# A change to a kernel

A Trainium2 kernel in raw Bass. Each change is traced through the code before it is run; then its result is given, and at the end why.

## The inputs

From the reference program:

~~~python
kernel_name = 'mk_adaln_d1_jaxref_r8_e43f67'
~~~

The reference program's inputs, by name, type and shape:

~~~text
L0_attn_x: float32 [2, 1024, 128]
L0_attn_W_q: float32 [128, 128]
L0_attn_b_q: float32 [128]
L0_attn_W_k: float32 [128, 128]
L0_attn_b_k: float32 [128]
L0_attn_W_v: float32 [128, 128]
L0_attn_b_v: float32 [128]
L0_attn_W_o: float32 [128, 128]
L0_attn_b_o: float32 [128]
L0_ffn_gate_w: float32 [16, 128]
L0_ffn_Wg: float32 [16, 256, 128]
L0_ffn_Wu: float32 [16, 256, 128]
L0_ffn_Wd: float32 [16, 128, 256]
L0_ffn_Ws_g: float32 [256, 128]
L0_ffn_Ws_u: float32 [256, 128]
L0_ffn_Ws_d: float32 [128, 256]
L0_c: float32 [2, 128]
L0_wmod: float32 [128, 768]
~~~

## The kernel

This version passes the check below. Parts that the changes do not touch are left out, as marked.

~~~python
from contextlib import ExitStack
import concourse.bass as bass
from concourse import mybir
P = 128
B, N, D = 2, 1024, 128
H = 16
E, F = 16, 256
CAP = 2 * N // E
FT = F // P
TILES = B * N // P
TPB = N // P
GT = 4
GROUPS = TILES // GT
GPB = GROUPS // B
GN = GT * P
HALF = N // 2
QUARTERS = HALF // P
ROUNDS = CAP // 8
ROWS = 2 * B * E
UNITS = 2 * B
WCOLS = 3 * FT * P
PAIRS = E // 2
PRODUCTS = PAIRS // 2 + 1
WSLOTS = 4
XSLOTS = 2 * UNITS
AHEAD = 6
LN_EPS = 1e-5
# ... lines 28 to 30 left out
ALU = mybir.AluOpType
ACT = mybir.ActivationFunctionType
AX_X = mybir.AxisListType.X
EARLY = {"c": (0, B), "bq": (B, B + 1), "eps": (B + 1, B + 2), "wmod": (B + 2, B + 2 + 6 * D)}
ATTN = {"wq": (0, 128), "wk": (128, 256), "wv": (256, 384), "wo": (384, 512), "bv": (512, 640),
        "bo": (640, 768), "gate": (768, 784)}
CONST = {"ident": (0, 128), "flip": (128, 256), "blocks": (256, 384), "heads": (384, 400),
         "dec": (400, 408), "epsdec": (408, 416)}
MOD_SA, MOD_CA, MOD_GA, MOD_SB, MOD_CB, MOD_GB = range(6)
def adaln_moe_block(nc, x, early, attn, bk_row, const, iota, wexp, out):
    xhat_rows = [nc.dram_tensor(f"xhat_rows{b}", [N, D], F32, kind="Internal").ap() for b in range(B)]
    base_rows = [nc.dram_tensor(f"base_rows{b}", [N, D], F32, kind="Internal").ap() for b in range(B)]
# ... lines 43 to 45 left out
    with ctx:
        def sb(name, shape, dt=F32):
            return ctx.enter_context(nc.sbuf_tensor(name, shape, dt))
        def sem(name):
            return ctx.enter_context(nc.semaphore(name))
        x_sb = sb("x_sb", [P, TILES, D])
        xg = sb("xg", [P, TILES, D])
        early_sb = sb("early_sb", [P, EARLY["wmod"][1]])
        attn_sb = sb("attn_sb", [P, ATTN["gate"][1]])
# ... lines 55 to 61 left out
        ones = sb("ones", [P, GN])
# ... lines 63 to 76 left out
        ga_diag = sb("ga_diag", [P, B, P])
        gb_diag = sb("gb_diag", [P, B, P])
        gb_row = sb("gb_row", [P, B, D])
        wo_gated = sb("wo_gated", [P, B, D])
        bo_gated = sb("bo_gated", [P, B, D])
# ... lines 82 to 89 left out
        qT = sb("qT", [P, TILES, P])
# ... lines 91 to 94 left out
        kv_heads = sb("kv_heads", [P, B, D + H])
        den = sb("den", [P, 2, GT, H])
        rden = sb("rden", [P, 2, GT, H])
        att = sb("att", [P, 2, GT, D])
        attT = sb("attT", [P, 2, GT, P])
        top = sb("top", [P, TILES])
        shifted = sb("shifted", [P, TILES, E])
# ... lines 102 to 131 left out
        y_sb = sb("y_sb", [P, TILES, D])
        def col(t, table, name):
            a, b = table[name]
            return t[:, a:b]
        def group(t, g):
            return t[:, g * GT:(g + 1) * GT, :]
        def tiled(p, width=P):
            return p.rearrange("p (t q) -> p t q", q=width)
        ident, flip = col(const_sb, CONST, "ident"), col(const_sb, CONST, "flip")
        blocks, heads = col(const_sb, CONST, "blocks"), col(const_sb, CONST, "heads")
        dec, epsdec = col(const_sb, CONST, "dec"), col(const_sb, CONST, "epsdec")
        eps_col = col(early_sb, EARLY, "eps")
        wmod_at = EARLY["wmod"][0]
        def modulation(j, b):
            return mod[:, j * B + b:j * B + b + 1]
        def gate_col(which, b):
            return gates[:, which, b:b + 1]
        psum = ctx.enter_context(nc.psum_tensor("psum", [P, 8 * GN], F32))
        def banks(i, n=1):
            return psum[:, i * GN:(i + n) * GN]
        q_ps, k_ps, v_ps = banks(0), banks(1), banks(2)
        kv_ps = (banks(3), banks(0))
        t_ps = (banks(4), banks(5))
        attT_ps = banks(5)
        route_ps = (banks(4), banks(6), banks(7), banks(4))
        o_ps = (banks(6, 2), banks(1, 2))
        y_ps = (banks(3), banks(0))
        mod_ps, ga_ps, warm_ps = banks(6), banks(7), banks(3)
        gb_ps, scoresT_ps = banks(5), banks(4)
        def norm_ps(n):
            return t_ps[n % 2] if n < GROUPS else route_ps[n - GROUPS]
        acc = (banks(0), banks(3), banks(5), banks(4))
        room = (banks(1), banks(2), banks(6), banks(7))
        hid_ps = room
        merge_ps = room[3]
        gu_ps, xeT_ps, eo_ps = room[0:2], room[2], room[3]
        x_in = [sem(f"x_in{g}") for g in range(GROUPS)]
        early_in, attn_in, const_in, bk_in = sem("early_in"), sem("attn_in"), sem("const_in"), sem("bk_in")
        bk_steps = sem("bk_steps")
        iota_in, shared_in = sem("iota_in"), sem("shared_in")
        w_in = [sem(f"w_in{n}") for n in range(WSLOTS)]
        rows_out, base_out = sem("rows_out"), sem("base_out")
        rows_in = [sem(f"rows_in{n}") for n in range(XSLOTS)]
        scattered = [sem(f"scattered{b}") for b in range(B)]
        base_in = [sem(f"base_in{g}") for g in range(GROUPS)]
        y_out = sem("y_out")
        ones_set = sem("ones_set")
        exp_c_done, silu_steps = sem("exp_c_done"), sem("silu_steps")
        mod_mm, ga_mm, mod_steps, gate_steps = sem("mod_mm"), sem("ga_mm"), sem("mod_steps"), sem("gate_steps")
        gadiag_done, gated_done = sem("gadiag_done"), sem("gated_done")
        gbdiag_done, gb_mm, gbrow_done = sem("gbdiag_done"), sem("gb_mm"), sem("gbrow_done")
        xg_done = sem("xg_done")
# ... lines 184 to 186 left out
        xhat_dve, xhat_pool = sem("xhat_dve"), sem("xhat_pool")
        xT_mm, hT_done = sem("xT_mm"), sem("hT_done")
        q_mm, k_mm, v_mm, kv_mm = sem("q_mm"), sem("k_mm"), sem("v_mm"), sem("kv_mm")
        q_done, k_done, v_done = sem("q_done"), sem("k_done"), sem("v_done")
        ksum_done, kvfull_done, kv_done = sem("ksum_done"), sem("kvfull_done"), sem("kv_done")
        o_mm, den_done, rden_done, att_done = sem("o_mm"), sem("den_done"), sem("rden_done"), sem("att_done")
        attT_mm, attT_done = sem("attT_mm"), sem("attT_done")
        y_mm, x1_done = sem("y_mm"), sem("x1_done")
        logit_mm = sem("logit_mm")
        top_done, shift_done, expd_done = sem("top_done"), sem("shift_done"), sem("expd_done")
# ... lines 197 to 208 left out
        MOD_COPIED, MOD_SCALES = 1, 3
        LISTED, MERGED = 1, 8
        BE = B * E
        def halves_b(g):
            return (xhat_act, (g + 1) * GT // 2) if g < GROUPS - 1 else (xhat_dve, (GROUPS + 1) * GT // 2)
        def number(p):
            k, odd = p
            return k * 2 + odd
        def before(p):
            k, odd = p
            return (k, 0) if odd else (k - 1, 1)
        def after(p):
            k, odd = p
            return (k + 1, 0) if odd else (k, 1)
        def x_slot(p, u):
            return p[1] * UNITS + u
        def w_slot(p, u):
            return p[1] * 2 + u // B
        FIRST, LAST = (0, 0), (PAIRS // 2 - 1, 1)
        def same(p, q):
            return isinstance(p[0], int) and p == q
        def by_product(p, u):
            return u >= B and (p[1] == 1 or same(p, FIRST))
        def products_before(p):
            return 0 if same(p, FIRST) else p[0] + 1
        def scatters_before(p, u):
            k, odd = p
            return u // B if same(p, FIRST) else k * 3 + odd * 2 + u // B - 1
        def all_steps(engine, step):
            for u in range(UNITS):
                step(FIRST, u)
            for u in range(UNITS - 1):
                step(after(FIRST), u)
            with engine.Fori(0, PAIRS // 2 - 1) as k:
                step((k, 1), UNITS - 1)
                for u in range(UNITS):
                    step((k + 1, 0), u)
                for u in range(UNITS - 1):
                    step((k + 1, 1), u)
            step(LAST, UNITS - 1)
        block = ctx.enter_context(nc.Block())
        @block.sync
        def _(sp):
            sp.dma_start(group(x_sb, 0), group(x_v, 0)).then_inc(x_in[0], 16)
            sp.dma_start(early_sb[:, :], early).then_inc(early_in, 16)
            sp.dma_start(bk_sb[:, :], bk_row).then_inc(bk_in, 16)
            sp.dma_start(group(x_sb, 1), group(x_v, 1)).then_inc(x_in[1], 16)
            sp.dma_start(const_sb[:, :], const).then_inc(const_in, 16)
            sp.dma_start(attn_sb[:, :], attn).then_inc(attn_in, 16)
            for g in range(2, GROUPS):
                sp.dma_start(group(x_sb, g), group(x_v, g)).then_inc(x_in[g], 16)
            sp.dma_start(wshared[:, :], wexp[E, :, :]).then_inc(shared_in, 16)
            sp.dma_start(iota_sb[:, :], iota).then_inc(iota_in, 16)
            for n in range(WSLOTS):
                sp.dma_start(wring[:, n, :], wexp[n, :, :]).then_inc(w_in[n], 16)
            for g in range(GROUPS):
                rows = slice((g % GPB) * GN, (g % GPB + 1) * GN)
                sp.wait_ge(x1_done, g + 1)
                sp.dma_start(base_rows[g // GPB][rows, :].rearrange("(t p) d -> p t d", p=P), group(xg, g)).then_inc(base_out, 16)
                sp.wait_ge(*halves_b(g))
                sp.wait_ge(xhat_pool, (GROUPS + g + 1) * GT // 2)
                sp.dma_start(xhat_rows[g // GPB][rows, :].rearrange("(t p) d -> p t d", p=P), group(xhat, g)).then_inc(rows_out, 16)
            with sp.Fori(1, PAIRS // 2) as k:
                for n in range(WSLOTS):
                    sp.wait_ge(eo_mm, (k - 1) * 2 * UNITS + B * (n + 1))
                    sp.dma_start(wring[:, n, :], wexp[bass.ds(k * WSLOTS + n, 1), :, :].rearrange("a p n -> p (a n)")).then_inc(w_in[n], 16)
            for g in range(GROUPS):
                if g % GPB == 0:
                    sp.wait_ge(scattered[g // GPB], 16 * (E - PRODUCTS))
                rows = slice((g % GPB) * GN, (g % GPB + 1) * GN)
                sp.dma_start(group(base_sb, g), base_rows[g // GPB][rows, :].rearrange("(t p) d -> p t d", p=P)).then_inc(base_in[g], 16)
            for g in range(GROUPS):
                sp.wait_ge(y_done, g + 1)
                sp.dma_start(group(out_v, g), group(y_sb, g)).then_inc(y_out, 16)
            sp.wait_ge(y_out, 16 * GROUPS)
        @block.gpsimd
        def _(pool):
            def normalise(n, src):
                g = n % GROUPS
                pool.wait_ge(minus_mean_done, n + 1)
                pool.wait_ge(rstd_done, n + 1)
                if n >= GROUPS:
                    pool.wait_ge(xT_mm, g + 1)
                for t in range(GT // 2):
                    m = n * GT + t
                    pool.tensor_scalar(xhat[:, g * GT + t, :], src[:, g * GT + t, :], minus_mean[:, m:m + 1], rstd[:, m:m + 1],
                                       op0=ALU.add, op1=ALU.mult).then_inc(xhat_pool, 1)
            normalise(0, x_sb)
            pool.wait_ge(bk_in, 16)
            pool.tensor_scalar(bk_high[:, :], bk_sb[:, 0:D], 1.0, 0.0, op0=ALU.mult, op1=ALU.add).then_inc(bk_steps, 1)
            pool.tensor_scalar(bk_self[:, :], bk_sb[:, 0:D], bk_sb[:, D + 1:D + 2], 0.0, op0=ALU.mult, op1=ALU.add).then_inc(bk_steps, 1)
            pool.wait_ge(bk_steps, 1)
            pool.tensor_scalar(bk_rest[:, :], bk_high[:, :].bitcast(F32), bk_sb[:, D:D + 1], 0.0, op0=ALU.mult, op1=ALU.add)\
                .then_inc(bk_steps, 1)
            pool.wait_ge(bk_steps, 3)
            pool.tensor_tensor(bk_parts[:, :], bk_self[:, :], bk_rest[:, :], op=ALU.add).then_inc(bk_steps, 1)
            for n in range(1, GROUPS):
                normalise(n, x_sb)
            pool.wait_ge(gated_done, 2)
            for g in range(GROUPS):
                pool.tensor_tensor(group(xg, g), group(x_sb, g),
                                   bo_gated[:, g // GPB:g // GPB + 1, :].to_broadcast([P, GT, D]),
                                   op=ALU.add).then_inc(xg_done, 1)
            pool.wait_ge(gate_steps, 4)
            for b in range(B):
                pool.tensor_scalar(gb_diag[:, b, :], ident, gate_col(1, b), 0.0, op0=ALU.mult, op1=ALU.add).then_inc(gbdiag_done, 1)
            for n in range(GROUPS, 2 * GROUPS):
                normalise(n, xg)
            for c in range(GROUPS):
                for f in range(FT):
# ... lines 319 to 323 left out
                    pool.tensor_tensor(hid_s[:, c % 2, f, :], gelu_s[:, c % 2, f, :], up_s[:, c % 2, f, :],
                                       op=ALU.mult).then_inc(shid_done, 1)
            def expert_batch(n):
                return n // B, n % B
            def gather(n):
                e, b = expert_batch(n)
                if n >= XSLOTS:
                    pool.wait_ge(xeT_mm, n - XSLOTS + 1)
                pool.indirect_dma_start(
                    out=xe[:, n % XSLOTS, :], out_offset=None, in_=xhat_rows[b],
                    in_offset=bass.IndirectOffsetOnAxis(ap=chosen_row[:, e, b:b + 1], axis=0)).then_inc(rows_in[n % XSLOTS], 16)
            def scatter(p, u):
                e, b = number(p) * 2 + u // B, u % B
                if scatters_before(p, u):
                    pool.wait_ge(scattered[b], 16 * scatters_before(p, u))
                pool.wait_ge(weighed_done, scatters_before(p, u) * B + b + 1)
                pool.indirect_dma_start(
                    out=base_rows[b], out_offset=bass.IndirectOffsetOnAxis(ap=chosen_row[:, e, b:b + 1], axis=0),
                    in_=weighed[:, u // B, b, :], in_offset=None, compute_op=ALU.add).then_inc(scattered[b], 16)
            pool.wait_ge(rows_out, 16 * GROUPS)
            pool.wait_ge(base_out, 16 * GROUPS)
# ... lines 345 to 353 left out
        def _(act):
            act.wait_ge(early_in, 16)
            act.activation(exp_c[:, :], col(early_sb, EARLY, "c"), ACT.Exp, scale=-1.0).then_inc(exp_c_done, 1)
            def norm_std(n):
                act.wait_ge(moments_done, (n + 1) * GT)
                act.activation(std[:, n * GT:(n + 1) * GT], moments[:, n * GT:(n + 1) * GT, 1], ACT.Sqrt,
                               bias=eps_col).then_inc(std_done, 1)
            def normalise_b(g):
                n = GROUPS + g
                act.wait_ge(shift_b_done, g + 1)
                act.wait_ge(xT_mm, g + 1)
                for t in range(GT // 2, GT):
                    m = n * GT + t
                    act.activation(xhat[:, g * GT + t, :], xg[:, g * GT + t, :], ACT.Identity, scale=rstd[:, m:m + 1],
                                   bias=shift_b[:, g * GT + t:g * GT + t + 1]).then_inc(xhat_act, 1)
            def modulated(n, scale, shift):
                g = n % GROUPS
                act.wait_ge(xT_mm, n + 1)
                act.activation(group(hT, g), tiled(norm_ps(n)), ACT.Identity, scale=scale[:, g // GPB:g // GPB + 1],
                               bias=modulation(shift, g // GPB)).then_inc(hT_done, 1)
            def modulated_a(g):
                if g == 0:
                    act.wait_ge(mod_steps, MOD_SCALES)
                modulated(g, scale_a, MOD_SA)
            def query(g):
                act.wait_ge(q_mm, g + 1)
                act.activation(group(qT, g), tiled(q_ps), ACT.Relu, bias=col(early_sb, EARLY, "bq")).then_inc(q_done, 1)
            def key(g):
                act.wait_ge(k_mm, g + 1)
                if g >= 2:
                    act.wait_ge(kv_mm, g - 1)
                act.activation(k_sb[:, g % 2, :, :], tiled(k_ps), ACT.Relu).then_inc(k_done, 1)
            norm_std(0)
            norm_std(1)
            modulated_a(0)
            norm_std(2)
            modulated_a(1)
            norm_std(3)
            for g in range(GROUPS):
                query(g)
                key(g)
                if g + 2 < GROUPS:
                    modulated_a(g + 2)
            def attention_out(g):
                act.wait_ge(attT_mm, g + 1)
                if g >= 2:
                    act.wait_ge(y_mm, g - 1)
                act.activation(attT[:, g % 2, :, :], tiled(attT_ps), ACT.Copy).then_inc(attT_done, 1)
            def modulated_b(g):
                modulated(GROUPS + g, scale_b, MOD_SB)
            attention_out(0)
            attention_out(1)
            norm_std(GROUPS)
            attention_out(2)
            normalise_b(0)
            modulated_b(0)
            norm_std(GROUPS + 1)
            normalise_b(1)
            attention_out(3)
            modulated_b(1)
            norm_std(GROUPS + 2)
            normalise_b(2)
            norm_std(GROUPS + 3)
            modulated_b(2)
            modulated_b(GROUPS - 1)
            for b in range(B):
                act.wait_ge(shift_done, (b + 1) * GPB)
                at = slice(b * TPB, (b + 1) * TPB)
                act.activation(expd[:, at, :], shifted[:, at, :], ACT.Exp).then_inc(expd_done, 1)
            act.wait_ge(gb_mm, 1)
            act.activation(gb_row[:, :, :], tiled(gb_ps[:, 0:B * D]), ACT.Copy).then_inc(gbrow_done, 1)
            for c in range(GROUPS):
                for f in range(FT):
                    n = c * FT + f + 1
                    act.wait_ge(sg_mm, n)
                    if c >= 2:
                        act.wait_ge(shid_done, n - 2 * FT)
                    act.activation(gelu_s[:, c % 2, f, :], hid_ps[f], ACT.Gelu).then_inc(sgelu_done, 1)
                    act.wait_ge(su_mm, n)
                    act.activation(up_s[:, c % 2, f, :], hid_ps[FT + f], ACT.Copy).then_inc(sup_done, 1)
            def evacuate_x(p, u):
                b = u % B
                act.wait_ge(xeT_mm, number(p) * UNITS + u + 1)
                act.activation(xeT[:, u, :], xeT_ps[:, u * P:(u + 1) * P], ACT.Identity,
                               scale=scale_b[:, b:b + 1], bias=modulation(MOD_SB, b)).then_inc(xeT_done, 1)
            def gelu(p, u):
                act.wait_ge(gu_mm, number(p) * UNITS + u + 1)
                act.activation(gelu_e[:, u, :, :], tiled(gu_ps[u % 2][:, 0:F]), ACT.Gelu).then_inc(gelu_done, 1)
            def high_part(p, u):
                b = u % B
                act.wait_ge(eo_mm, number(p) * UNITS + u + 1)
                if not same(p, FIRST):
                    act.wait_ge(back_mm, (products_before(p) - 1) * B + b + 1)
                act.activation(eo_hi[:, b, :], eo_ps[:, 0:D], ACT.Copy,
                               scale=chosen_w[:, bass.ds(number(p) * 2 + 1, 1), b]).then_inc(hi_done, 1)
                act.activation(eo_full[:, b, :], eo_ps[:, 0:D], ACT.Copy,
                               scale=chosen_w[:, bass.ds(number(p) * 2 + 1, 1), b]).then_inc(hi_done, 1)
            def step(p, u):
                if u + 1 < UNITS:
                    evacuate_x(p, u + 1)
                elif not same(p, LAST):
                    evacuate_x(after(p), 0)
                gelu(p, u)
                if u == UNITS - 1:
                    if by_product(p, u - 1):
                        high_part(p, u - 1)
                elif u == 0 and not same(p, FIRST) and by_product(before(p), UNITS - 1):
                    high_part(before(p), UNITS - 1)
            def gate_moe(g):
                act.wait_ge(back_mm, B * (PRODUCTS - 1) + g // GPB + 1)
                act.activation(moeT[:, g, :], acc[g], ACT.Copy, scale=gate_col(1, g // GPB)).then_inc(moe_act, 1)
            act.wait_ge(merge_steps, MERGED)
            evacuate_x(FIRST, 0)
# ... lines 467 to 471 left out
        def _(dve):
            dve.memset(ones[:, :], 1.0).then_inc(ones_set, 1)
            dve.wait_ge(ones_set, 1)
            dve.tensor_copy(ones_two[:, :], ones[0:2, 0:P]).then_inc(ones_set, 1)
            def norm_stats(n, src):
                g = n % GROUPS
                for t in range(GT):
                    dve.bn_stats(stats[:, n * GT + t, :], src[:, g * GT + t, :]).then_inc(stats_done, 1)
                for t in range(GT):
                    dve.wait_ge(stats_done, n * GT + t + 1)
                    dve.bn_aggr(moments[:, n * GT + t, :], stats[:, n * GT + t, :]).then_inc(moments_done, 1)
            def norm_factors(n):
                at = slice(n * GT, (n + 1) * GT)
                dve.wait_ge(moments_done, (n + 1) * GT)
                dve.tensor_scalar_mul(minus_mean[:, at], moments[:, at, 0], -1.0).then_inc(minus_mean_done, 1)
                dve.wait_ge(std_done, n + 1)
                dve.reciprocal(rstd[:, at], std[:, at]).then_inc(rstd_done, 1)
                dve.wait_ge(rstd_done, n + 1)
            def normalise(n, src):
                g = n % GROUPS
                norm_factors(n)
                if n >= GROUPS:
                    dve.wait_ge(xT_mm, g + 1)
                for t in range(GT // 2, GT):
                    m = n * GT + t
                    dve.tensor_scalar(xhat[:, g * GT + t, :], src[:, g * GT + t, :], minus_mean[:, m:m + 1], rstd[:, m:m + 1],
                                      op0=ALU.add, op1=ALU.mult).then_inc(xhat_dve, 1)
            def norm_factors_b(g):
                at = slice((GROUPS + g) * GT, (GROUPS + g + 1) * GT)
                norm_factors(GROUPS + g)
                dve.tensor_tensor(shift_b[:, g * GT:(g + 1) * GT], minus_mean[:, at], rstd[:, at], op=ALU.mult)\
                    .then_inc(shift_b_done, 1)
            dve.wait_ge(x_in[0], 16)
# ... lines 505 to 509 left out
            dve.wait_ge(silu_steps, 2)
            dve.tensor_tensor(silu_c[:, :], col(early_sb, EARLY, "c"), sig_c[:, :], op=ALU.mult).then_inc(silu_steps, 1)
            normalise(0, x_sb)
            dve.wait_ge(x_in[1], 16)
# ... lines 514 to 526 left out
            raw = mod[:, :].rearrange("p (j b) -> p j b", b=B)[:, MOD_GA:MOD_GB + 1:MOD_GB - MOD_GA, :]
            dve.tensor_scalar(gate_sign[:, :, :], raw, 0.0, 2.0, op0=ALU.is_ge, op1=ALU.mult).then_inc(gate_steps, 1)
            dve.tensor_scalar(gate_turned[:, :, :], raw, -1.0, 0.25, op0=ALU.mult, op1=ALU.max).then_inc(gate_steps, 1)
            dve.wait_ge(gate_steps, 2)
            dve.scalar_tensor_tensor(gate_size[:, :, :], raw, 0.25, gate_turned[:, :, :], op0=ALU.max, op1=ALU.max)\
                .then_inc(gate_steps, 1)
            dve.wait_ge(gate_steps, 3)
            dve.scalar_tensor_tensor(gates[:, :, :], gate_sign[:, :, :], -1.0, gate_size[:, :, :], op0=ALU.add, op1=ALU.mult)\
                .then_inc(gate_steps, 1)
            dve.wait_ge(gate_steps, 4)
            dve.wait_ge(const_in, 16)
            for b in range(B):
                dve.tensor_scalar_mul(ga_diag[:, b, :], ident, gate_col(0, b)).then_inc(gadiag_done, 1)
            def heads_of(b):
                dve.wait_ge(kv_mm, (b + 1) * GPB)
                dve.tensor_copy(ksum[:, b:b + 1], kv_ps[b][:, D:D + 1]).then_inc(ksum_done, 1)
                dve.wait_ge(ksum_done, b + 1)
                dve.scalar_tensor_tensor(kv_full[:, b, :], col(attn_sb, ATTN, "bv"), ksum[:, b:b + 1],
                                         kv_ps[b][:, 0:D], op0=ALU.mult, op1=ALU.add).then_inc(kvfull_done, 1)
                dve.tensor_scalar_mul(kv_heads[:, b, D:D + H], heads, ksum[:, b:b + 1]).then_inc(kv_done, 1)
                dve.wait_ge(kvfull_done, b + 1)
                dve.tensor_tensor(kv_heads[:, b, 0:D], kv_full[:, b, :], blocks, op=ALU.mult).then_inc(kv_done, 1)
            for g in range(GROUPS):
                if g >= 2:
                    dve.wait_ge(kv_mm, g - 1)
                dec_g = dec[:, (g % GPB) * GT:(g % GPB + 1) * GT].unsqueeze(2)
                dve.tensor_copy(v_sb[:, g % 2, :, D:D + 1], dec_g).then_inc(v_done, 1)
                dve.wait_ge(v_mm, g + 1)
                dve.tensor_tensor(v_sb[:, g % 2, :, 0:D], tiled(v_ps), dec_g.to_broadcast([P, GT, D]),
                                  op=ALU.mult).then_inc(v_done, 1)
                if g == 1:
                    dve.wait_ge(ga_mm, 1)
                    dve.wait_ge(attn_in, 16)
                    for name, gated in (("wo", wo_gated), ("bo", bo_gated)):
                        dve.tensor_tensor(gated[:, :, :], tiled(ga_ps[:, 0:B * D]),
                                          col(attn_sb, ATTN, name).unsqueeze(1).to_broadcast([P, B, D]),
                                          op=ALU.mult).then_inc(gated_done, 1)
                if g == GPB:
                    heads_of(0)
            def divide(g):
                s = g % 2
                dve.wait_ge(o_mm, g + 1)
                if g >= 2:
                    dve.wait_ge(attT_mm, g - 1)
                eps_g = epsdec[:, (g % GPB) * GT:(g % GPB + 1) * GT]
                o = tiled(o_ps[s], 256)
                dve.tensor_tensor(den[:, s, :, :], o[:, :, D:D + H], eps_g.unsqueeze(2).to_broadcast([P, GT, H]),
                                  op=ALU.add).then_inc(den_done, 1)
                dve.wait_ge(den_done, g + 1)
                dve.reciprocal(rden[:, s, :, :], den[:, s, :, :]).then_inc(rden_done, 1)
                dve.wait_ge(rden_done, g + 1)
                dve.tensor_tensor(att[:, s, :, :].rearrange("p t (h k) -> p t h k", h=H),
                                  o[:, :, 0:D].rearrange("p t (h k) -> p t h k", h=H),
                                  rden[:, s, :, :].unsqueeze(3).to_broadcast([P, GT, H, D // H]),
                                  op=ALU.mult).then_inc(att_done, 1)
            def residual(g):
                dve.wait_ge(y_mm, g + 1)
                dve.wait_ge(xg_done, g + 1)
                dve.tensor_tensor(group(xg, g), group(xg, g), tiled(y_ps[g % 2]), op=ALU.add).then_inc(x1_done, 1)
                dve.wait_ge(x1_done, g + 1)
            def soften_in(g):
                at = slice(g * GT, (g + 1) * GT)
                logits = tiled(route_ps[g][:, 0:GT * E], E)
                dve.wait_ge(logit_mm, g + 1)
                dve.tensor_reduce(top[:, at], logits, axis=AX_X, op=ALU.max).then_inc(top_done, 1)
                dve.wait_ge(top_done, g + 1)
                dve.tensor_tensor(shifted[:, at, :], logits, top[:, at].unsqueeze(2).to_broadcast([P, GT, E]),
                                  op=ALU.subtract).then_inc(shift_done, 1)
            def soften_out():
                for b in range(B):
                    at = slice(b * TPB, (b + 1) * TPB)
                    dve.wait_ge(expd_done, b + 1)
                    dve.tensor_reduce(total[:, at], expd[:, at, :], axis=AX_X, op=ALU.add).then_inc(total_done, 1)
                dve.wait_ge(total_done, B)
                dve.reciprocal(rtotal[:, :], total[:, :]).then_inc(rtotal_done, 1)
                dve.wait_ge(rtotal_done, 1)
                for b in range(B):
                    at = slice(b * TPB, (b + 1) * TPB)
                    dve.tensor_tensor(scores[:, :, :, b, :], expd[:, at, :].rearrange("p (h q) e -> p q h e", h=2),
                                      rtotal[:, at].rearrange("p (h q) -> p q h", h=2).unsqueeze(3).to_broadcast([P, QUARTERS, 2, E]),
                                      op=ALU.mult).then_inc(score_done, 1)
            divide(0)
            divide(1)
            heads_of(1)
            residual(0)
            norm_stats(GROUPS, xg)
            divide(2)
            norm_factors_b(0)
            residual(1)
            norm_stats(GROUPS + 1, xg)
            divide(3)
            norm_factors_b(1)
            residual(2)
            norm_stats(GROUPS + 2, xg)
            soften_in(0)
            norm_factors_b(2)
            residual(3)
            norm_stats(GROUPS + 3, xg)
            normalise(GROUPS + 3, xg)
            soften_in(1)
            soften_in(2)
            soften_in(3)
            soften_out()
            dve.wait_ge(scoresT_mm, 1)
            for r in range(ROUNDS):
                at = slice(8 * r, 8 * r + 8)
                now, then = work[:, r % 2, :] if r else scoresT_ps[0:ROWS, :], work[:, (r + 1) % 2, :]
                if r:
                    dve.wait_ge(strike_done, r)
                dve.max(best[:, at], now).then_inc(max_done, 1)
                dve.wait_ge(max_done, r + 1)
                if r < ROUNDS - 1:
                    if r:
# ... lines 640 to 649 left out
            def by_batch(a):
                return a.rearrange("p (b e) -> p b e", b=B)
# ... lines 652 to 657 left out
            dve.wait_ge(merge_steps, LISTED + 3)
            dve.tensor_tensor(place_add[:, :], place_gap[:, :], first_wins[:, :], op=ALU.mult).then_inc(merge_steps, 1)
            dve.wait_ge(merge_steps, LISTED + 5)
            for chosen in (chosen_row, chosen_at):
                dve.tensor_tensor(chosen[:, :, :].rearrange("p e b -> p b e"), by_batch(second_place[:, :]),
                                  by_batch(place_add[:, :]), op=ALU.add).then_inc(merge_steps, 1)
            def way_back(p, b):
                if not same(p, FIRST):
                    dve.wait_ge(back_mm, (products_before(p) - 1) * B + b + 1)
                dve.tensor_scalar(back[:, b, :], iota_sb[:, :], chosen_at[:, bass.ds(number(p) * 2 + 1, 1), b], None,
                                  op0=ALU.is_equal).then_inc(back_done, 1)
            def hidden(p, u):
                dve.wait_ge(gelu_done, number(p) * UNITS + u + 1)
                dve.tensor_tensor(hid_e[:, u, :, :], gelu_e[:, u, :, :], tiled(gu_ps[u % 2][:, F:2 * F]),
                                  op=ALU.mult).then_inc(hid_done, 1)
            def take_out(p, u):
                b = u % B
# ... lines 675 to 679 left out
                else:
# ... lines 681 to 684 left out
                    dve.scalar_tensor_tensor(weighed[:, u // B, b, :], eo_ps[:, 0:D], w, gb_row[:, b, :],
                                             op0=ALU.mult, op1=ALU.mult).then_inc(weighed_done, 1)
            def step(p, u):
                hidden(p, u)
                if u:
                    take_out(p, u - 1)
                elif not same(p, FIRST):
                    take_out(before(p), UNITS - 1)
                if by_product(p, u):
                    way_back(p, u % B)
# ... lines 695 to 701 left out
            def finish(g):
                dve.wait_ge(base_in[g], 16)
                dve.wait_ge(moeT_mm, g + 1)
                dve.tensor_tensor(group(y_sb, g), group(base_sb, g), tiled(room[g]), op=ALU.add).then_inc(y_done, 1)
            for g in range(GROUPS):
                finish(g)
        @block.tensor
        def _(pe):
            pe.wait_ge(ones_set, 1)
            for _ in range(WARM):
                pe.matmul(warm_ps, ones[:, 0:P], ones[:, :], start=True, stop=True)
            pe.wait_ge(silu_steps, 3)
            pe.wait_ge(early_in, 16)
            for j in range(6):
                last = pe.matmul(mod_ps[:, j * B:(j + 1) * B], early_sb[:, wmod_at + j * D:wmod_at + (j + 1) * D],
                                 silu_c[:, :], start=True, stop=True)
            last.then_inc(mod_mm, 1)
            def transposes(n):
                g = n % GROUPS
                pe.wait_ge(xhat_pool, (n + 1) * GT // 2)
                for t in range(GT):
                    if t == GT // 2:
                        if n < GROUPS:
                            pe.wait_ge(xhat_dve, (n + 1) * GT // 2)
                        else:
                            pe.wait_ge(*halves_b(g))
                    last = pe.transpose(norm_ps(n)[:, t * P:(t + 1) * P], xhat[:, g * GT + t, :], ident)
                last.then_inc(xT_mm, 1)
            def query(g):
                pe.wait_ge(hT_done, g + 1)
                if g:
                    pe.wait_ge(q_done, g)
                pe.matmul(tiled(q_ps), col(attn_sb, ATTN, "wq"), group(hT, g), start=True, stop=True).then_inc(q_mm, 1)
            def key(g):
                if g:
                    pe.wait_ge(k_done, g)
                pe.matmul(tiled(k_ps), ones_two[:, :], bk_parts[:, :].unsqueeze(1).to_broadcast([2, GT, D]), start=True, stop=False)
                for t in range(GT):
                    last = pe.matmul(k_ps[:, t * D:(t + 1) * D], hT[:, g * GT + t, :], col(attn_sb, ATTN, "wk"),
                                     start=False, stop=t == GT - 1)
                last.then_inc(k_mm, 1)
            def value(g):
                if g:
                    pe.wait_ge(v_done, 2 * g)
                for t in range(GT):
                    last = pe.matmul(v_ps[:, t * D:(t + 1) * D], hT[:, g * GT + t, :], col(attn_sb, ATTN, "wv"),
                                     start=True, stop=True)
                last.then_inc(v_mm, 1)
            def sum_kv(g):
                pe.wait_ge(k_done, g + 1)
                pe.wait_ge(v_done, 2 * g + 2)
                if g == GPB:
                    pe.wait_ge(q_done, GROUPS)
                for t in range(GT):
                    n = (g % GPB) * GT + t
                    last = pe.matmul(kv_ps[g // GPB][:, 0:D + 1], k_sb[:, g % 2, t, :], v_sb[:, g % 2, t, :],
                                     start=n == 0, stop=n == TPB - 1)
                last.then_inc(kv_mm, 1)
            pe.wait_ge(const_in, 16)
            transposes(0)
            pe.wait_ge(attn_in, 16)
            query(0)
            transposes(1)
            pe.wait_ge(bk_steps, 4)
            key(0)
            pe.wait_ge(hT_done, 1)
            transposes(2)
            value(0)
            for g in range(1, GROUPS):
                query(g)
                key(g)
                if g == 1:
                    pe.wait_ge(hT_done, 2)
                    transposes(3)
                value(g)
                if g == 1:
                    pe.wait_ge(gadiag_done, B)
                    pe.matmul(ga_ps[:, 0:B * D], ones[:, 0:P], ga_diag[:, :, :].rearrange("p b d -> p (b d)"), start=True, stop=True)\
                        .then_inc(ga_mm, 1)
                if g < GROUPS - 1:
                    sum_kv(g - 1)
            def attend(g):
                b = g // GPB
                if g % GPB == 0:
                    pe.wait_ge(kv_done, 2 * b + 2)
                if g == 0:
                    pe.wait_ge(gated_done, 2)
                if g == 1:
                    pe.wait_ge(k_done, GROUPS)
                    pe.wait_ge(v_done, 2 * GROUPS)
                if g >= 2:
                    pe.wait_ge(att_done, g - 1)
                for t in range(GT):
                    last = pe.matmul(o_ps[g % 2][:, t * 256:t * 256 + D + H], qT[:, g * GT + t, :], kv_heads[:, b, :],
                                     start=True, stop=True)
                last.then_inc(o_mm, 1)
            def turn_attention(g):
                pe.wait_ge(att_done, g + 1)
                pe.wait_ge(hT_done, GROUPS)
                if g:
                    pe.wait_ge(attT_done, g)
                for t in range(GT):
                    last = pe.transpose(attT_ps[:, t * P:(t + 1) * P], att[:, g % 2, t, :], ident)
                last.then_inc(attT_mm, 1)
            def project(g):
                pe.wait_ge(attT_done, g + 1)
                if g < 2:
                    pe.wait_ge(kvfull_done, g + 1)
                else:
                    pe.wait_ge(x1_done, g - 1)
                for t in range(GT):
                    last = pe.matmul(y_ps[g % 2][:, t * D:(t + 1) * D], attT[:, g % 2, t, :], wo_gated[:, g // GPB, :],
                                     start=True, stop=True)
                last.then_inc(y_mm, 1)
            def route(g):
                pe.wait_ge(hT_done, GROUPS + g + 1)
                for t in range(GT):
                    last = pe.matmul(route_ps[g][:, t * E:(t + 1) * E], hT[:, g * GT + t, :], col(attn_sb, ATTN, "gate"),
                                     start=True, stop=True)
                last.then_inc(logit_mm, 1)
            def shared_gate(c, f):
                if c:
                    pe.wait_ge(sgelu_done, (c - 1) * FT + f + 1)
                pe.matmul(tiled(hid_ps[f]), wshared[:, f * P:(f + 1) * P], group(hT, c), start=True, stop=True).then_inc(sg_mm, 1)
            def shared_up(c, f):
                if c:
                    pe.wait_ge(sup_done, (c - 1) * FT + f + 1)
                pe.matmul(tiled(hid_ps[FT + f]), wshared[:, (FT + f) * P:(FT + f + 1) * P], group(hT, c),
                          start=True, stop=True).then_inc(su_mm, 1)
            def shared_down(c):
                pe.wait_ge(shid_done, (c + 1) * FT)
                for f in range(FT):
                    last = pe.matmul(acc[c], wshared[:, (2 * FT + f) * P:(2 * FT + f + 1) * P], hid_s[:, c % 2, f, :],
                                     start=f == 0, stop=False, skip_group_check=True)
                last.then_inc(sdown_mm, 1)
            attend(0)
            sum_kv(GROUPS - 2)
            attend(1)
            turn_attention(0)
            sum_kv(GROUPS - 1)
            project(0)
            turn_attention(1)
            attend(2)
            project(1)
            attend(3)
            turn_attention(2)
            transposes(GROUPS)
            project(2)
            route(0)
            turn_attention(3)
            pe.wait_ge(att_done, GROUPS)
            transposes(GROUPS + 1)
            project(3)
            route(1)
            pe.wait_ge(shared_in, 16)
            shared_gate(0, 0)
            transposes(GROUPS + 2)
            route(2)
            pe.wait_ge(shift_done, 1)
            transposes(GROUPS + 3)
            route(3)
            shared_gate(0, 1)
            pe.wait_ge(score_done, B)
            for q in range(QUARTERS):
                last = pe.transpose(scoresT_ps[0:ROWS, q * P:(q + 1) * P], scores[:, q, :, :, :].rearrange("p h b e -> p (h b e)"), ident)
            last.then_inc(scoresT_mm, 1)
            pe.wait_ge(gbdiag_done, B)
            pe.wait_ge(attT_done, GROUPS)
            pe.matmul(gb_ps[:, 0:B * D], ones[:, 0:P], gb_diag[:, :, :].rearrange("p b d -> p (b d)"), start=True, stop=True)\
                .then_inc(gb_mm, 1)
            pe.wait_ge(shift_done, GROUPS - 1)
            shared_up(0, 0)
            shared_up(0, 1)
            for c in range(1, GROUPS):
# ... lines 876 to 880 left out
                if c == 1:
                    pe.wait_ge(x1_done, GROUPS)
                if c < GROUPS - 1:
                    shared_down(c - 1)
# ... lines 885 to 889 left out
            for k in range(2):
                last = pe.matmul(merge_ps[:, (4 + k) * BE:(5 + k) * BE], flip, lists[:, k, 1, :], start=True, stop=True)
            last.then_inc(flip_mm, 1)
            pe.wait_ge(gbrow_done, 1)
            shared_down(GROUPS - 2)
            shared_down(GROUPS - 1)
            def turn(p, u, first=False):
                pe.wait_ge(rows_in[x_slot(p, u)], (p[0] + 1) * 16)
                if not first:
                    pe.wait_ge(xeT_done, number(p) * UNITS + u)
                pe.transpose(xeT_ps[:, u * P:(u + 1) * P], xe[:, x_slot(p, u), :], ident).then_inc(xeT_mm, 1)
            def gate_up(p, u):
                if u % B == 0:
                    pe.wait_ge(w_in[w_slot(p, u)], (p[0] + 1) * 16)
                pe.wait_ge(xeT_done, number(p) * UNITS + u + 1)
                for j in range(2 * FT):
                    last = pe.matmul(gu_ps[u % 2][:, j * P:(j + 1) * P], wring[:, w_slot(p, u), j * P:(j + 1) * P], xeT[:, u, :],
                                     start=True, stop=True)
                last.then_inc(gu_mm, 1)
            def down(p, u):
                pe.wait_ge(hid_done, number(p) * UNITS + u + 1)
                if u or not same(p, FIRST):
                    q, v = (p, u - 1) if u else (before(p), UNITS - 1)
                    if by_product(q, v):
                        pe.wait_ge(hi_done, (products_before(q) * B + v % B + 1) * 2)
                    else:
                        pe.wait_ge(weighed_done, scatters_before(q, v) * B + v % B + 1)
                for f in range(FT):
                    last = pe.matmul(eo_ps[:, 0:D], hid_e[:, u, f, :],
                                     wring[:, w_slot(p, u), (2 * FT + f) * P:(2 * FT + f + 1) * P], start=f == 0, stop=f == FT - 1)
                last.then_inc(eo_mm, 1)
            def put_back(p, b):
                pe.wait_ge(lo_done, products_before(p) * B + b + 1)
                pe.wait_ge(back_done, products_before(p) * B + b + 1)
                for k, part in enumerate((eo_hi, eo_lo)):
                    for c in range(GPB):
                        last = pe.matmul(acc[b * GPB + c], part[:, b, :], back[:, b, c * GN:(c + 1) * GN],
                                         start=False, stop=same(p, LAST) and k == 1, skip_group_check=True)
                last.then_inc(back_mm, 1)
            def step(p, u):
                if u + 1 < UNITS:
                    turn(p, u + 1)
                elif not same(p, LAST):
                    turn(after(p), 0)
                gate_up(p, u)
                if u:
                    down(p, u - 1)
                elif not same(p, FIRST):
                    down(before(p), UNITS - 1)
                if u < B and not same(p, FIRST) and by_product(before(p), B):
                    put_back(before(p), u)
# ... lines 941 to 943 left out
            def token_major(g):
                for t in range(GT):
                    last = pe.transpose(room[g][:, t * P:(t + 1) * P], moeT[:, g, t * P:(t + 1) * P], ident)
                last.then_inc(moeT_mm, 1)
# ... lines 948 to 956 left out
WARM = 3
LATE_ROUND = 10
def kernel(L0_attn_x, L0_attn_W_q, L0_attn_b_q, L0_attn_W_k, L0_attn_b_k, L0_attn_W_v, L0_attn_b_v, L0_attn_W_o,
# ... lines 960 to 965 left out
    def a(v):
        return np.asarray(v)
    def wide(v):
        return np.broadcast_to(a(v)[None, :], (P, D))
# ... lines 970 to 972 left out
    bk_row = np.concatenate([np.tile(a(L0_attn_b_k), (2, 1)), np.array([[1, 0], [-1, 1]], f32)], axis=1)
# ... lines 974 to 980 left out
    iota = np.tile(np.arange(N, dtype=f32), (P, 1))
    def expert_layout(wg, wu, wd):
        n = wg.shape[0]
        gate_up = np.concatenate([wg.transpose(0, 2, 1), wu.transpose(0, 2, 1)], axis=2)
        down = wd.transpose(0, 2, 1).reshape(n, FT, P, D).transpose(0, 2, 1, 3).reshape(n, P, FT * D)
        return np.concatenate([gate_up, down], axis=2)
# ... lines 987 to 992 left out
    args = [nc.dram_tensor(k, v.shape, F32, kind="ExternalInput").ap() for k, v in arrays.items()]
    args.append(nc.dram_tensor("out_y", (B, N, D), F32, kind="ExternalOutput").ap())
# ... lines 995 to 998 left out
~~~

## The check

Each version is built for the chip and then run in the instruction-level simulator with its race detector on. The run must end, and the outputs must be finite and agree with the reference within bounds. A version can fail by a data race, a semaphore race, a deadlock, NaN or inf, wrong values, a read of memory that it has not written, or a refusal by the build. The simulator fills memory that was never written with NaN and refuses most reads of bytes that still belong to an earlier tile.

## Change 1, to the kernel above

~~~diff
--- before.py
+++ after.py
@@ -154,8 +154,8 @@
         t_ps = (banks(4), banks(5))
         attT_ps = banks(5)
         route_ps = (banks(4), banks(6), banks(7), banks(4))
-        o_ps = (banks(6, 2), banks(1, 2))
-        y_ps = (banks(3), banks(0))
+        o_ps = (banks(6, 2), banks(6, 2), banks(1, 2), banks(6, 2))
+        y_ps = (banks(3), banks(3), banks(0), banks(3))
         mod_ps, ga_ps, warm_ps = banks(6), banks(7), banks(3)
         gb_ps, scoresT_ps = banks(5), banks(4)
         def norm_ps(n):
@@ -546,7 +546,7 @@
                 dve.tensor_scalar_mul(kv_heads[:, b, D:D + H], heads, ksum[:, b:b + 1]).then_inc(kv_done, 1)
                 dve.wait_ge(kvfull_done, b + 1)
                 dve.tensor_tensor(kv_heads[:, b, 0:D], kv_full[:, b, :], blocks, op=ALU.mult).then_inc(kv_done, 1)
-            for g in range(GROUPS):
+            def value(g):
                 if g >= 2:
                     dve.wait_ge(kv_mm, g - 1)
                 dec_g = dec[:, (g % GPB) * GT:(g % GPB + 1) * GT].unsqueeze(2)
@@ -554,22 +554,13 @@
                 dve.wait_ge(v_mm, g + 1)
                 dve.tensor_tensor(v_sb[:, g % 2, :, 0:D], tiled(v_ps), dec_g.to_broadcast([P, GT, D]),
                                   op=ALU.mult).then_inc(v_done, 1)
-                if g == 1:
-                    dve.wait_ge(ga_mm, 1)
-                    dve.wait_ge(attn_in, 16)
-                    for name, gated in (("wo", wo_gated), ("bo", bo_gated)):
-                        dve.tensor_tensor(gated[:, :, :], tiled(ga_ps[:, 0:B * D]),
-                                          col(attn_sb, ATTN, name).unsqueeze(1).to_broadcast([P, B, D]),
-                                          op=ALU.mult).then_inc(gated_done, 1)
-                if g == GPB:
-                    heads_of(0)
             def divide(g):
                 s = g % 2
                 dve.wait_ge(o_mm, g + 1)
                 if g >= 2:
                     dve.wait_ge(attT_mm, g - 1)
                 eps_g = epsdec[:, (g % GPB) * GT:(g % GPB + 1) * GT]
-                o = tiled(o_ps[s], 256)
+                o = tiled(o_ps[g], 256)
                 dve.tensor_tensor(den[:, s, :, :], o[:, :, D:D + H], eps_g.unsqueeze(2).to_broadcast([P, GT, H]),
                                   op=ALU.add).then_inc(den_done, 1)
                 dve.wait_ge(den_done, g + 1)
@@ -582,7 +573,7 @@
             def residual(g):
                 dve.wait_ge(y_mm, g + 1)
                 dve.wait_ge(xg_done, g + 1)
-                dve.tensor_tensor(group(xg, g), group(xg, g), tiled(y_ps[g % 2]), op=ALU.add).then_inc(x1_done, 1)
+                dve.tensor_tensor(group(xg, g), group(xg, g), tiled(y_ps[g]), op=ALU.add).then_inc(x1_done, 1)
                 dve.wait_ge(x1_done, g + 1)
             def soften_in(g):
                 at = slice(g * GT, (g + 1) * GT)
@@ -605,17 +596,28 @@
                     dve.tensor_tensor(scores[:, :, :, b, :], expd[:, at, :].rearrange("p (h q) e -> p q h e", h=2),
                                       rtotal[:, at].rearrange("p (h q) -> p q h", h=2).unsqueeze(3).to_broadcast([P, QUARTERS, 2, E]),
                                       op=ALU.mult).then_inc(score_done, 1)
+            value(0)
+            value(1)
+            dve.wait_ge(ga_mm, 1)
+            dve.wait_ge(attn_in, 16)
+            for name, gated in (("wo", wo_gated), ("bo", bo_gated)):
+                dve.tensor_tensor(gated[:, :, :], tiled(ga_ps[:, 0:B * D]),
+                                  col(attn_sb, ATTN, name).unsqueeze(1).to_broadcast([P, B, D]),
+                                  op=ALU.mult).then_inc(gated_done, 1)
+            heads_of(0)
+            value(2)
             divide(0)
             divide(1)
-            heads_of(1)
+            value(3)
             residual(0)
             norm_stats(GROUPS, xg)
-            divide(2)
+            heads_of(1)
             norm_factors_b(0)
             residual(1)
             norm_stats(GROUPS + 1, xg)
+            divide(2)
+            norm_factors_b(1)
             divide(3)
-            norm_factors_b(1)
             residual(2)
             norm_stats(GROUPS + 2, xg)
             soften_in(0)
@@ -767,32 +769,19 @@
             pe.wait_ge(hT_done, 1)
             transposes(2)
             value(0)
-            for g in range(1, GROUPS):
-                query(g)
-                key(g)
-                if g == 1:
-                    pe.wait_ge(hT_done, 2)
-                    transposes(3)
-                value(g)
-                if g == 1:
-                    pe.wait_ge(gadiag_done, B)
-                    pe.matmul(ga_ps[:, 0:B * D], ones[:, 0:P], ga_diag[:, :, :].rearrange("p b d -> p (b d)"), start=True, stop=True)\
-                        .then_inc(ga_mm, 1)
-                if g < GROUPS - 1:
-                    sum_kv(g - 1)
             def attend(g):
                 b = g // GPB
                 if g % GPB == 0:
                     pe.wait_ge(kv_done, 2 * b + 2)
                 if g == 0:
                     pe.wait_ge(gated_done, 2)
-                if g == 1:
+                elif g == 2:
                     pe.wait_ge(k_done, GROUPS)
                     pe.wait_ge(v_done, 2 * GROUPS)
-                if g >= 2:
-                    pe.wait_ge(att_done, g - 1)
+                else:
+                    pe.wait_ge(att_done, min(g, 2))
                 for t in range(GT):
-                    last = pe.matmul(o_ps[g % 2][:, t * 256:t * 256 + D + H], qT[:, g * GT + t, :], kv_heads[:, b, :],
+                    last = pe.matmul(o_ps[g][:, t * 256:t * 256 + D + H], qT[:, g * GT + t, :], kv_heads[:, b, :],
                                      start=True, stop=True)
                 last.then_inc(o_mm, 1)
             def turn_attention(g):
@@ -805,12 +794,12 @@
                 last.then_inc(attT_mm, 1)
             def project(g):
                 pe.wait_ge(attT_done, g + 1)
-                if g < 2:
-                    pe.wait_ge(kvfull_done, g + 1)
+                if g % 2 == 0:
+                    pe.wait_ge(kvfull_done, g // 2 + 1)
                 else:
-                    pe.wait_ge(x1_done, g - 1)
+                    pe.wait_ge(x1_done, g // 2 + 1)
                 for t in range(GT):
-                    last = pe.matmul(y_ps[g % 2][:, t * D:(t + 1) * D], attT[:, g % 2, t, :], wo_gated[:, g // GPB, :],
+                    last = pe.matmul(y_ps[g][:, t * D:(t + 1) * D], attT[:, g % 2, t, :], wo_gated[:, g // GPB, :],
                                      start=True, stop=True)
                 last.then_inc(y_mm, 1)
             def route(g):
@@ -834,18 +823,34 @@
                     last = pe.matmul(acc[c], wshared[:, (2 * FT + f) * P:(2 * FT + f + 1) * P], hid_s[:, c % 2, f, :],
                                      start=f == 0, stop=False, skip_group_check=True)
                 last.then_inc(sdown_mm, 1)
+            query(1)
+            key(1)
+            pe.wait_ge(hT_done, 2)
+            transposes(3)
+            value(1)
+            pe.wait_ge(gadiag_done, B)
+            pe.matmul(ga_ps[:, 0:B * D], ones[:, 0:P], ga_diag[:, :, :].rearrange("p b d -> p (b d)"), start=True, stop=True)\
+                .then_inc(ga_mm, 1)
+            sum_kv(0)
+            query(2)
+            sum_kv(1)
+            key(2)
+            value(2)
             attend(0)
-            sum_kv(GROUPS - 2)
+            query(3)
+            key(3)
+            turn_attention(0)
             attend(1)
-            turn_attention(0)
-            sum_kv(GROUPS - 1)
+            value(3)
             project(0)
+            sum_kv(2)
             turn_attention(1)
+            sum_kv(3)
+            project(1)
             attend(2)
-            project(1)
+            transposes(GROUPS)
             attend(3)
             turn_attention(2)
-            transposes(GROUPS)
             project(2)
             route(0)
             turn_attention(3)
~~~

### Trace

1. The diff, hunk by hunk.
   - PSUM map: `o_ps` becomes four entries, banks 6-7, 6-7, 1-2, 6-7. `y_ps` becomes banks 3, 3, 0, 3.
   - VectorE: the `for g in range(GROUPS)` loop becomes `value(g)`, and the gated products and `heads_of(0)` leave it.
   - `divide` reads `o_ps[g]`; `residual` reads `y_ps[g]`.
   - VectorE order: value 0, 1, gated, heads_of(0), value 2, divide 0, 1, value 3, residual 0, stats, heads_of(1), norm_factors_b(0), residual 1, stats, divide 2, norm_factors_b(1), divide 3, and on.
   - TensorE: the query/key/value loop is removed. `attend` has new waits on `k_done`, `v_done`, `att_done`. `project` has new waits on `kvfull_done`, `x1_done`.
   - TensorE order is respelled. `transposes(GROUPS)` moves from after `turn_attention(2)` to before `attend(3)`.
   - No hunk touches the ScalarE or GpSimd block.

2. Constants: TILES = 16, GT = 4, GROUPS = 4, GPB = 2. New `o_ps` and `y_ps` views have the old widths (two banks, one bank), so operand shapes and engines stay legal and no space is added.

3. Does `attend(0)` overwrite banks 6-7 while `ga_ps` (bank 7) or `mod_ps` (bank 6) is needed? `pe.wait_ge(gated_done, 2)` covers both reads of bank 7. The printed `mod_mm` use precedes the gate chain; the copy out of `mod_ps` lies in left-out lines, but its result `mod` feeds `gates`, `ga_diag` and so `ga_mm`, before `gated_done`. Ordered.

4. Does `attend(1)` overwrite banks 6-7 under `divide(0)`? It waits `att_done >= min(1, 2)` = 1. `divide(0)` reads `o` twice, for `den` and for `att`; `att` follows waits on `den_done` and `rden_done`, so value 1 covers both. `attend(3)` waits `att_done >= 2`, covering `divide(1)`. Both reuses are guarded.

5. Banks 1-2 in `attend(2)`: last users are `k_ps` and `v_ps`. It waits `kv_done >= 4`, `k_done >= 4` and `v_done >= 8`, which are the last ScalarE read of bank 1 and the last VectorE read of bank 2. Closed.

6. Bank 3 in `project`. `project(0)` waits `kvfull_done >= 1`; `heads_of(0)` reads `kv_ps[0]` for `ksum` first and then for `kv_full`, with a `ksum_done` wait between. `project(1)` waits `x1_done >= 1`, `project(3)` waits `x1_done >= 2`, so residuals 0 and 1 have read bank 3. `project(2)` in bank 0 waits `kvfull_done >= 2`, and `sum_kv(2)` entered bank 0 after `q_done >= 4`. Every change of owner has a wait.

7. SBUF slots. `k_sb` slot 0 is refilled by `key(2)` on ScalarE after `kv_mm >= 1`; `sum_kv(0)` is on TensorE before `key(2)`. Slot 1 for `key(3)` needs `kv_mm >= 2`, and `sum_kv(1)` precedes `key(3)` there. `v_sb` uses the same thresholds in `value(2)` and `value(3)`. `att` slot 0 in `divide(2)` waits `attT_mm >= 1`, slot 1 in `divide(3)` waits `attT_mm >= 2`. Sound.

8. Early progress: can TensorE and VectorE block one another? `value(0)`, `value(1)`, then `ga_mm` is raised after TensorE's `value(1)`. `heads_of(0)` needs `kv_mm >= 2`, met by `sum_kv(1)` ahead of `attend(0)`. VectorE `value(2)` needs `v_mm >= 3`, also ahead of `attend(0)`. `divide(0)` and `divide(1)` need `o_mm` 1 and 2; between them TensorE runs query 3, key 3 and `turn_attention(0)`, whose `att_done >= 1` comes from `divide(0)`. VectorE `value(3)` needs `v_mm >= 4`, raised after `attend(1)`. ScalarE passes `key(3)` and reaches `attention_out(0)` with `attT_mm` = 1. `project(0)` then gives `y_mm` = 1 and `residual(0)` gives `x1_done` = 1.

9. Middle progress. TensorE runs `sum_kv(2)`, `turn_attention(1)` (`attT_mm` = 2), `sum_kv(3)` (`kv_mm` = 4), `project(1)` (`y_mm` = 2). ScalarE does `attention_out(1)` and `norm_std(4)`, which needs `moments_done >= 20` from `norm_stats(4)` after `residual(0)`. VectorE does `heads_of(1)`, `norm_factors_b(0)` (`shift_b_done` = 1) and `residual(1)`. `attend(2)` then has `kv_done` = 4 and raises `o_mm` to 3. All these waits can be met.

10. Next on TensorE is `transposes(GROUPS)`, n = 4, g = 0. Who supplies its inputs? First `pe.wait_ge(xhat_pool, 10)`: GpSimd normalises groups 0 to 4, two tiles each, giving 10, with `rstd_done >= 5` and `xT_mm >= 1` already met. At t = 2 it executes `pe.wait_ge(*halves_b(g))`. For g = 0 < 3 this is `(xhat_act, 2)`.

11. The printed increments of `xhat_act` are in ScalarE's `normalise_b`, two per group. ScalarE's order is `attention_out(1)`, `norm_std(GROUPS)`, `attention_out(2)`, `normalise_b(0)`, `modulated_b(0)`. So `xhat_act` stays 0 until `attention_out(2)` is past. That call opens with `act.wait_ge(attT_mm, g + 1)`, that is `attT_mm >= 3`. The Trainium skill states that ScalarE's queue is strict FIFO, so `normalise_b(0)` cannot overtake it.

12. Who raises `attT_mm` to 3? Only `turn_attention`, once per call. After `turn_attention(0)` and `turn_attention(1)` it is 2. The third call, `turn_attention(2)`, now stands after `transposes(GROUPS)` and `attend(3)`. TensorE waits for `xhat_act >= 2`, ScalarE waits for `attT_mm >= 3`, and each supplier sits behind the other's wait. Before the change `turn_attention(2)` preceded `transposes(GROUPS)`, which is what let ScalarE through.

13. Could reordering or another engine break the circle? The skill allows TensorE to pull only weight loads ahead; matmuls stay in program order. GpSimd writes tiles 0-1 of group 0 and raises `xhat_pool`, not `xhat_act`. VectorE's `normalise` raises `xhat_dve` and is called for n = 7 only in this phase. The left-out ScalarE lines lie after `evacuate_x(FIRST, 0)`, behind the stuck wait. Nothing frees it.

14. Consequence elsewhere: VectorE completes `divide(2)` (`o_mm` = 3, `attT_mm` = 2) and then stops in `norm_factors_b(1)` on `std_done >= 6`, since `norm_std(5)` is behind `modulated_b(0)` on ScalarE. The sync queue stops at the group-0 `halves_b` wait. The whole kernel stands still.

15. Weighing: the bank rotations and slot reuses traced up to that point are ordered, so no race is expected earlier. The two-engine cycle depends on no timing and holds on every schedule. The forecast is a deadlock at the moved `transposes(GROUPS)`, TensorE on `xhat_act >= 2` and ScalarE on `attT_mm >= 3`.

Verdict before the run: it deadlocks (chance of passing: 2 in 100).

### Result

The version deadlocked.

~~~text
DeadlockException: Deadlock detected!
simulate(): machine quiescent with 27 timeline(s) still parked — deadlock:
  Core 0: PE waits for ACT, ACT waits for PE.
  The program has branches, so an instruction said to be still to come may never run.
  Core 0: PE is stuck at I-1510 (Matmult, kernel.py:730): xhat_act (Sem151) is 0 and must be >= 2. ACT I-516 (Activation, kernel.py:367) would add 1, but comes 3 instructions after I-512, where ACT is stuck; 5 more instructions would add to it.
  Core 0: ACT is stuck at I-512 (EventSemaphore, just before kernel.py:401): attT_mm (Sem170) is 2 and must be
~~~

## Trying a fix

Steps 10 to 12 found this fault. PE stuck on `xhat_act`, 0 against 2, is the moved `transposes(GROUPS)`; ACT stuck with `attT_mm` at 2 is `attention_out(2)`. The message is cut before ACT's threshold, which the code makes 3. The repair puts `turn_attention(2)` first.

~~~diff
--- before.py
+++ after.py
@@ -849,7 +849,7 @@
             project(1)
             attend(2)
-            transposes(GROUPS)
             attend(3)
             turn_attention(2)
+            transposes(GROUPS)
             project(2)
             route(0)
~~~

`divide(2)` lets `turn_attention(2)` raise `attT_mm` to 3; ScalarE then reaches `normalise_b(0)` and raises `xhat_act` to 2. `modulated_b(0)` and `norm_std(GROUPS + 1)` follow, freeing `norm_factors_b(1)` and then `divide(3)` ahead of `turn_attention(3)`. Banks 1-2 and 6-7 are guarded by `att_done >= 4` before reuse. No count changes. The remaining risk is a race in the new order that the deadlock hid; none shows in the printed waits. Chance of passing: 90 in 100.

The patched version passed the check.

The run confirms, in the simulator, that the new order ends with right values and no race; the patched version was not run on a chip. The patch cures the cycle and adds no wait. It gives up one part of the change, the early `transposes(GROUPS)` ahead of `attend(3)` and `turn_attention(2)`; the bank rotation and the other moves stay. The order of ScalarE's calls is another place where the circle could be cut.

## Why change 1 failed

The deciding rule is in the code: each queue stops at an unmet wait, so a call that feeds another engine must not stand behind a wait which that engine can meet only after being fed. Before the change `turn_attention(2)` came ahead of `transposes(GROUPS)` and protected ScalarE's `attention_out(2)` and `normalise_b(0)`. The Trainium skill lists unsatisfiable semaphore waits as a cause of hangs, so a chip should hang too; not run.

The trace in hindsight. The forecast of the trace was right, and steps 10 to 12 decided it. Step 14's stop also recounts: `norm_std(5)` stands behind `modulated_b(0)`, so `std_done` stays at 5 and `norm_factors_b(1)` waits for 6. Step 3 left the copy out of `mod_ps` to unprinted lines and said so. The deadlock confirms that execution gets as far as the moved transposes, as steps 8 and 9 held. The patched version differs from the failing one only in the place of one TensorE call, so its run supports, in the simulator, the bank and slot orderings of steps 3 to 7.

To carry over. When a block is moved earlier on one engine's queue, take each semaphore it waits for, find the increment on the other engine, and check that no wait ahead of that increment needs something the move has placed later.
